# A change to a kernel

A Trainium2 kernel in raw Bass. Each change is traced through the code before it is run; then its result is given, and at the end why.

## The inputs

From the reference program:

~~~python
kernel_name = 'mk_gnn_resnorm_d2_gnn_r8_43d098'
~~~

The reference program's inputs, by name, type and shape:

~~~text
x: float32 [6250, 128]
src: int32 [100000]
dst: int32 [100000]
edge_attr_64: float32 [100000, 64]
edge_weight: float32 [100000]
L0_gnn_Wm: float32 [257, 128]
L0_gnn_bm: float32 [128]
L0_gnn_W1: float32 [256, 128]
L0_gnn_b1: float32 [128]
L0_gnn_W2: float32 [128, 128]
L0_gnn_b2: float32 [128]
L1_gnn_node_att_W: float32 [3, 128, 128]
L1_gnn_rel_att_W: float32 [3, 128, 128]
L1_gnn_rel_att_W1: float32 [3, 64, 128]
L1_gnn_rel_att_b1: float32 [3, 128]
L1_gnn_rel_att_W2: float32 [3, 128]
L1_gnn_rel_att_b2: float32 [3]
L1_gnn_node_fc_W: float32 [128, 128]
L1_gnn_node_fc_b: float32 [128]
L1_gnn_edge_fc_W: float32 [64, 64]
L1_gnn_edge_fc_b: float32 [64]
L1_gnn_out_fc_W: float32 [256, 128]
L1_gnn_out_fc_b: float32 [128]
L1_gnn_gate_W: float32 [128, 1]
L1_gnn_gate_b: float32 [1]
~~~

## The kernel

This version passes the check below. Parts that the changes do not touch are left out, as marked.

~~~python
from contextlib import ExitStack
import concourse.bass as bass
from concourse import mybir
F32 = mybir.dt.float32
I32 = mybir.dt.int32
BF16 = mybir.dt.bfloat16
F32R = mybir.dt.float32r
ALU = mybir.AluOpType
ACT = mybir.ActivationFunctionType
X = mybir.AxisListType.X
P = 128
N, E, D, DE, M = 6250, 100000, 128, 64, 3
# ... lines 13 to 15 left out
JC = 8
JP = JC * P
GJ = 4
NG = 8
IJ = GJ * NG
TAIL = 4
NBLK = -(-N // P)
# ... lines 23 to 32 left out
EP = 784
# ... lines 34 to 37 left out
MINIT = -(-(NT - TAIL * GJ) // IJ)
MAXIT = -(-(NT + -(-N // W) - TAIL * GJ) // IJ)
assert MAXIT * IJ + TAIL * GJ <= JP and NBLK == CB * NCH and NT < PAD_DST
GATE_BANKS = (7, 0, 1, 2, 3, 4)
class Count:
    def __init__(self, eng, sem, base=0):
        self.eng, self.sem, self.base, self.n = eng, sem, base, 0
    def add(self, ins):
        self.n += 1
        ins.then_inc(self.sem, 1)
        return self.n
    def wait(self, n=None):
        self.eng.wait_ge(self.sem, self.base + (self.n if n is None else n))
# ... lines 51 to 68 left out
def tensors(nc, ctx):
# ... lines 70 to 77 left out
    t["src_col"] = sb("src_col", [P, JP], I32)
# ... lines 79 to 86 left out
    t["acc"] = sb("acc", [P, 5, ACCW])
# ... lines 88 to 93 left out
class Carve:
    def __init__(self, region):
        self.region, self.at = region, 0
    def __call__(self, cols, dt=F32, parts=P):
        words = cols if dt in (F32, I32) else -(-cols // 2)
        ap = self.region[0:parts, self.at:self.at + words]
        self.at += words
        assert self.at <= self.region.shape[1], self.at
        return ap if dt == F32 else ap.bitcast(dt)
def phase_tables(nc, new_sems, t, i, d):
    with ExitStack() as ctx:
        (ld, ldw, cst, ch, stt, peS, peR, peT, cpT, flat, back, pb, bcp) = new_sems("a_loaded", "a_ws_loaded", "a_consts", "a_chain", "a_tiles_stored",
            "a_prefix_done", "a_rows_done", "a_transposed", "a_transposed_copied",
            "a_flat_stored", "a_base_moved", "a_b_product", "a_b_copied")
        jr, = new_sems.kept("a_jobs_gathered")
        ldx = new_sems("a_x_even_loaded", "a_x_odd_loaded")
        bst = new_sems("a_b_even_stored", "a_b_odd_stored")
        accf = t["acc"][:, :, :].rearrange("p a b -> p (a b)")
# ... lines 112 to 120 left out
        zero = ca(M * P)
# ... lines 122 to 129 left out
        base = ca(JC)
# ... lines 131 to 139 left out
        def _(pool):
# ... lines 141 to 145 left out
            c.add(nc.gpsimd.affine_select(out=ident[:, :], in_=ident[:, :], compare_op=ALU.not_equal, fill=1.0,
                                          base=0, pattern=[[-1, P]], channel_multiplier=1))
            c.add(nc.gpsimd.affine_select(out=upper, in_=ones, compare_op=ALU.is_gt, fill=0.0,
                                          base=0, pattern=[[1, P]], channel_multiplier=-1))
            c.add(nc.gpsimd.iota(tnum, [[P, TC]], base=0, channel_multiplier=1, allow_small_or_imprecise_dtypes=True))
            c.add(nc.gpsimd.iota(jnum, [[P, JC]], base=0, channel_multiplier=1, allow_small_or_imprecise_dtypes=True))
            c.add(nc.gpsimd.iota(t["iota_w"][:, :], [[1, W]], base=0, channel_multiplier=0,
                                 allow_small_or_imprecise_dtypes=True))
            c.add(nc.gpsimd.iota(t["iota_r"][:, :], [[1, P]], base=0, channel_multiplier=0,
                                 allow_small_or_imprecise_dtypes=True))
            c.add(nc.gpsimd.iota(t["iota_c"][:, :], [[P, NBLK]], base=0, channel_multiplier=1,
                                 allow_small_or_imprecise_dtypes=True))
            c.add(nc.gpsimd.memset(t["pick"][:, M:M + 1], 1.0))
            assert c.n == 11
            pool.wait_ge(stt, 16)
            pool.wait_ge(ch, CH_TJ)
            for k in range(JC):
                pool.indirect_dma_start(job[:, k, :], None, d["tiles"],
                                        bass.IndirectOffsetOnAxis(t["tile_of_job"][:, k:k + 1], 0)).then_inc(jr, 16)
        @block.sync
        def _(sp):
# ... lines 167 to 174 left out
            sp.wait_ge(ch, CH_REC)
            sp.dma_start(d["tiles"].rearrange("(c p) w -> p c w", p=P), rec).then_inc(stt, 16)
            sp.dma_start(d["gates"][NT // P * P:TC * P, :], zero[0:TC * P - NT // P * P, :]).then_inc(flat, 16)
            sp.dma_start(d["runs"][EC:EC + 1, :], zero[0:1, 0:P]).then_inc(flat, 16)
# ... lines 179 to 185 left out
            sp.wait_ge(ch, CH_BASE)
            sp.dma_start(d["base"].rearrange("(c p) -> c p", p=P), baseI).then_inc(back, 16)
# ... lines 188 to 196 left out
        def _(dve):
            c = Count(dve, ch)
# ... lines 199 to 205 left out
            c.link(nc.vector.scalar_tensor_tensor(real, dd, float(PAD_DST), dd, ALU.is_lt, ALU.mult))
# ... lines 207 to 213 left out
            c.add(nc.vector.tensor_tensor_scan(kcum[:, 1:TC], ones[:, 0:TC - 1], km[:, 0:TC - 1], 0.0,
                                               ALU.mult, ALU.add))
            c.link(nc.vector.reduce_sum(kall, km, X))
            assert c.n == CH_KM
# ... lines 218 to 221 left out
            c.add(nc.vector.memset(zero, 0.0))
            c.wait()
            assert c.n == CH_REC
            c.link(nc.vector.tensor_scalar(t["nit"][:, 0:1], bank[1][:, 0:1], float(NT - TAIL * GJ + IJ - 1), None, ALU.add))
# ... lines 226 to 234 left out
            assert c.n == CH_TJ
            dve.wait_ge(jr, 16 * JC)
            c.link(nc.vector.tensor_tensor(tmp8, jnum, job[:, :, START], ALU.subtract))
            c.link(nc.vector.scalar_tensor_tensor(base, tmp8, float(W), job[:, :, FIRST], ALU.mult, ALU.add))
            c.link(nc.vector.tensor_scalar(base, base, float(N), None, ALU.min))
            c.link(nc.vector.tensor_tensor(rel, job[:, :, DST:DST + P],
                                           base.unsqueeze(2).to_broadcast([P, JC, P]), ALU.subtract))
            c.link(nc.vector.tensor_tensor(linked, jnum, job[:, :, START], ALU.is_equal))
            c.link(nc.vector.scalar_tensor_tensor(linked, job[:, :, ST], 1.0, linked, ALU.subtract, ALU.mult))
            c.add(nc.vector.tensor_scalar(linkt[:, :, 0], linked, 1.0, BIG, ALU.add, ALU.mult))
            c.add(nc.vector.tensor_scalar(linkt[:, :, 1], rel[:, :, P - 1], 0.0, BIG, ALU.not_equal, ALU.mult))
            dve.wait_ge(peT, 1)
            c.add(nc.vector.tensor_copy(baseI, bank[0][0:JC, 0:P]))
            assert c.n == CH_BASE
            for n, dst in enumerate((t["src_col"], t["rel_col"])):
                for half in range(2):
                    dve.wait_ge(peT, 2 + 2 * n + half)
                    nc.vector.tensor_copy(dst[:, half * 512:half * 512 + 512],
                                          bank[2 + half][:, :]).then_inc(cpT, 1)
        @block.tensor
        def _(pe):
# ... lines 256 to 266 left out
            pe.wait_ge(ch, CH_KM)
# ... lines 268 to 270 left out
            pe.wait_ge(ch, CH_KM + 2)
# ... lines 272 to 278 left out
            pe.wait_ge(ch, CH_TJ + 3)
            nc.tensor.matmul(bank[0][0:JC, 0:P], base, ident[:, :], start=True, stop=True).then_inc(peT, 1)
            pe.wait_ge(ch, CH_BASE)
            for n, field in enumerate((job[:, :, SRC:SRC + P], rel)):
                for half in range(2):
                    if n:
                        pe.wait_ge(cpT, 2 * n - 1 + half)
                    for k in range(4):
                        last = nc.tensor.matmul(bank[2 + half][:, k * P:(k + 1) * P], field[:, half * 4 + k, :],
                                                ident[:, :], start=True, stop=True)
                    last.then_inc(peT, 1)
        @block.scalar
        def _(act):
            for c in range(NCH):
                act.wait_ge(pb, c + 1)
                if c >= 2:
                    act.wait_ge(bst[c % 2], 16 * (c // 2))
                nc.scalar.activation(bo[c % 2][:, 0:4 * P], bank[4][:, :], ACT.Copy)
                nc.scalar.activation(bo[c % 2][:, 4 * P:CN], bank[5][:, 0:CN - 4 * P], ACT.Copy).then_inc(bcp, 1)
CH_KM = 12
# ... lines 299 to 308 stand in the diff
    return eng.value_load(t["nit"][0:1, 0:1], min_val=MINIT, max_val=MAXIT)
def iterations_but_one(eng, t):
    return eng.value_load(t["nit"][0:1, 1:2], min_val=MINIT - 1, max_val=MAXIT - 1)
def gather_rows(nc, pool, t, table, idx, rows, idx_ready, rows_used, rows_turned, gathered):
    rest = iterations_but_one(pool, t)
    def group(lap, q):
        pool.wait_ge(idx_ready, lap * NG + (q + 1))
        pool.wait_ge(rows_used, lap * NG + (q + 1))
        gathers(q)
    def gathers(q):
        hold(pool)
        for j in range(GJ):
            s = q * GJ + j
            pool.indirect_dma_start(rows[:, s, :], None, table,
                                    bass.IndirectOffsetOnAxis(idx[:, s:s + 1], 0)).then_inc(gathered[q], 16)
    for q in range(NG):
        group(0, q)
    with pool.Fori(0, rest) as it:
        for q in range(NG):
            pool.wait_ge(rows_turned, it * NG + (NG + q - LAG + 1 + NG))
# ... lines 329 to 331 left out
    for q in range(TAIL):
# ... lines 333 to 335 left out
RG = 6
# ... lines 337 to 343 left out
UC = NE // 2
assert PG == 2 * UNITS and NE == 2 * UC
# ... lines 346 to 352 left out
def phase_runs(nc, new_sems, t, i, d):
    with ExitStack() as ctx:
        (ld, wld, pre, pre2, ch, ex, flg, hse, tm, ra, dt, gc, ohd, sel, cnt, has, fxi, fxd, enT, enc, enb,
         hr, hrc, gd, h1, h1c, h2, h2d, xbd, xl, owl, owp, owc, ows) = new_sems(*["b_" + n for n in (
                "tables_loaded", "weights_loaded", "fold_product", "fold_copied", "chain", "extra_chain", "flag_rows",
# ... lines 358 to 362 left out
        fg, fsc = new_sems.kept("b_fix_gathered", "b_fix_stored")
        gat = new_sems.kept(*[f"b_gathered{s}" for s in range(RG)])
        hst = new_sems(*[f"b_runs_stored{s}" for s in range(HB)])
        eld = new_sems("b_even_features_loaded", "b_odd_features_loaded")
        gst = new_sems(*[f"b_gates_stored{s}" for s in range(2)])
        cb = Carve(t["acc"][:, 2:5, :].rearrange("p a b -> p (a b)"))
# ... lines 369 to 373 left out
        idx = ca(EP, I32)
# ... lines 375 to 402 left out
        negH1 = t["acc"][:, 0, :]
        xb = t["acc"][:, 1, 0:NP].rearrange("p (b f) -> p b f", f=P)
# ... lines 405 to 413 left out
        def _(pool):
            pool.wait_ge(ld, 5 * 16)
            for g in range(PG):
                s = g % RG
                if g >= RG:
                    pool.wait_ge(ch, r_done(4 * (g - RG) + 3))
                if g >= LEASH + 2:
                    pool.wait_ge(dt, (g - LEASH) // 2)
                for j in range(GJ):
                    k = g * GJ + j
                    pool.indirect_dma_start(rows[:, s, j, :], None, d["B"],
                                            bass.IndirectOffsetOnAxis(idx[:, k:k + 1], 0)).then_inc(gat[s], 16)
# ... lines 426 to 428 left out
            pool.indirect_dma_start(fixrows, None, d["runs"],
                                    bass.IndirectOffsetOnAxis(fixI[:, 0:1], 0)).then_inc(fg, 16)
            pool.wait_ge(fxd, 1)
            pool.indirect_dma_start(d["runs"], bass.IndirectOffsetOnAxis(fixI[:, 0:1], 0), fixed, None
# ... lines 433 to 435 left out
        def _(sp):
            by_part = lambda ap, off: ap[off:off + EC].rearrange("(p k) -> p k", p=P)
            sp.dma_start(idx, by_part(i["src"], 0)).then_inc(ld, 16)
# ... lines 439 to 462 left out
            for b in range(EP // ST16):
                sp.wait_ge(ch, r_done(ST16 * b + ST16 - 1))
# ... lines 465 to 474 left out
        def _(pe):
# ... lines 476 to 571 left out
            pe.wait_ge(ch, LASTR)
# ... lines 573 to 576 left out
        def _(act):
# ... lines 578 to 584 left out
            def relus(u):
                for m in range(M):
# ... lines 587 to 590 left out
                    nc.scalar.activation(rt[u % 2][m].rearrange("p (h e) -> p h e", h=2),
                                         two(4 + n % 2 * 2, 0, G4), ACT.Relu, bias=bf[:, m:m + 1]).then_inc(ra, 1)
# ... lines 593 to 599 left out
            nc.scalar.activation(wout, bank[3][:, :], ACT.Copy, scale=1.0 / 3.0).then_inc(owc, 1)
            relus(0)
            act.wait_ge(ows, 16)
            for g in range(PG):
                u = g // 2
                if g % 2 == 0:
# ... lines 606 to 610 left out
                    nc.scalar.activation(gout[u % 2][0:2 * W, :], bank[3][0:2 * W, :], ACT.Copy).then_inc(gc, 1)
                    k, at = divmod(u + 1, UC)
                    if at == UC - 1 and k + 2 < NEC:
# ... lines 614 to 617 left out
                if 0 <= c < NC4 and off == 0:
# ... lines 619 to 622 left out
                    nc.scalar.activation(hrep[:, 0:n], bank[0][:, 0:n], ACT.Copy).then_inc(hrc, 1)
                if 0 <= c < NC4 and off == 2:
                    z, n = widths(c)
                    act.wait_ge(h1, c + 1)
                    nc.scalar.activation(negH1[:, c * G4:c * G4 + n], bank[2][:, 0:n], ACT.Identity, bias=nhb1, scale=-1.0
# ... lines 628 to 632 left out
        def _(dve):
            c = Count(dve, ex)
# ... lines 635 to 644 left out
            c.add(nc.vector.tensor_tensor(pen, cross, single, ALU.mult))
            c.add(nc.vector.tensor_scalar(scr, dF[:, 0:EP], dF[:, 0:1], 0.0, ALU.is_equal, ALU.add, accum_out=fix))
            c.link(nc.vector.tensor_scalar(rst, rst, -BIG, None, ALU.mult))
            nc.vector.scalar_tensor_tensor(fixI, t["iota_c"][:, 0:1], float(EP), fix, ALU.mult, ALU.add
# ... lines 649 to 657 left out
            c.add(nc.vector.tensor_scalar(nhb1, hb1, -1.0, None, ALU.mult))
            c.link(nc.vector.tensor_scalar(total, t["iota_c"][:, :], t["iota_c"][:, 0:1], None, ALU.subtract))
            c.link(nc.vector.memset(side[0:1, 0:1], -1.0))
            for n in range(2):
                c.add(nc.vector.tensor_scalar(mine[n], total, side[:, 2 * n:2 * n + 1], -1.0, ALU.subtract, ALU.mult))
            dve.wait_ge(pre, 2)
            c.add(nc.vector.tensor_scalar(crossrow, bank[2][:, 0:P], 1.0, BIG, ALU.subtract, ALU.mult))
            c.link(nc.vector.tensor_scalar(penrow, bank[2][:, P:2 * P], 1.0, BIG, ALU.subtract, ALU.mult))
            nc.vector.memset(scr[:, 0:1], 0.0).then_inc(pre2, 1)
            def extra(g):
# ... lines 668 to 671 left out
                if 0 <= b < NBLK and off == 0:
                    count(b)
# ... lines 674 to 682 left out
            def step(k):
                s, j = k // GJ % RG, k % GJ
                if j == 0:
                    dve.wait_ge(gat[s], 64 * (k // (GJ * RG) + 1))
                nc.vector.scalar_tensor_tensor(rows[:, s, j, :], wwb, wgt[:, k:k + 1], rows[:, s, j, :],
                                               ALU.mult, ALU.add).then_inc(ch, 1)
            def run(k):
# ... lines 690 to 693 left out
                dve.wait_ge(ch, 2 * k + 1)
                n = HB * ST16
                nc.vector.scalar_tensor_tensor(H[:, k % n, :], H[:, (k - 1) % n, :], rst[:, k:k + 1], rows[:, s, j, :],
                                               ALU.add, ALU.max).then_inc(ch, 1)
            def mark_owner(b):
# ... lines 699 to 701 left out
                nc.vector.scalar_tensor_tensor(oh[b % 2], t["iota_r"][:, :], mine[0][:, b:b + 1], later,
                                               ALU.is_ge, ALU.mult).then_inc(ohd, 1)
            def count(b):
# ... lines 705 to 709 left out
            def has_edges():
                dve.wait_ge(cnt, NBLK)
                dve.wait_ge(has, 1)
                c.link(nc.vector.scalar_tensor_tensor(total, cp[:, 0, :], float(EP), cp[:, 1, :], ALU.mult, ALU.add))
# ... lines 714 to 717 left out
                c.link(nc.vector.scalar_tensor_tensor(prev, cp[:, 0, :], float(EP), cp[:, 1, :], ALU.mult, ALU.add))
                c.link(nc.vector.tensor_tensor(t["has_n"][:, :], total, prev, ALU.is_gt))
                nc.vector.scalar_tensor_tensor(total, total, -float(1 + EC), t["has_n"][:, :], ALU.add, ALU.mult
# ... lines 721 to 723 left out
            def part_of_dst(k):
# ... lines 725 to 728 left out
                nc.vector.scalar_tensor_tensor(G[:, 0:n], bank[1][:, 0:n], bm, hrep[:, 0:n], ALU.add, ALU.mult
# ... lines 730 to 755 left out
def hold(eng):
    eng.nop(nofuse=True)
def blocks_view(bank, a, z):
    return bank[:, 0:(z - a) * P].rearrange("p (b f) -> p b f", f=P)
def phase_nodes0(nc, new_sems, t, i, d):
    with ExitStack() as ctx:
        (wld, ert, erc, p1, mx, p2, va, ask, root, sh, ln, xt, xtc, hp, hpc, gt, st, ch) = new_sems(*["n_" + n for n in (
                "weights_loaded", "rows_turned", "rows_copied", "hidden_product", "hidden_bounded", "out_product",
                "x_added", "root_asked", "root_done", "shift_done", "normed", "x1_turned", "x1_copied", "h_rows",
                "h_rows_copied", "gates_turned", "eps", "chain")])
        jgs, = new_sems.kept("n_gates_gathered")
        x1s = new_sems("n_x1_even_stored", "n_x1_odd_stored")
        hst = new_sems("n_h_even_stored", "n_h_odd_stored")
        gat = new_sems.kept(*[f"n_rows_gathered{c}" for c in range(NC4)])
        ca = region(nc, ctx, "n_region", 8190)
        cb = Carve(t["acc"][:, 2:5, :].rearrange("p a b -> p (a b)"))
# ... lines 772 to 783 left out
        negH1 = t["acc"][:, 0, :]
        xb = t["acc"][:, 1, 0:NP].rearrange("p (b f) -> p b f", f=P)
# ... lines 786 to 807 left out
        def _(pool):
            for b in range(NBLK):
                if b % 4 == 0 and b // 4 >= 3:
                    pool.wait_ge(ert, b // 4 - 2)
                pool.indirect_dma_start(ends[:, b, :], None, d["runs"],
                                        bass.IndirectOffsetOnAxis(t["end_idx"][:, b:b + 1], 0)).then_inc(gat[b // 4], 16)
            for k in range(JC):
                pool.indirect_dma_start(jg[:, k, :, :].rearrange("p m e -> p (m e)"), None, d["gates"][0:TC * P, :],
                                        bass.IndirectOffsetOnAxis(t["tile_of_job"][:, k:k + 1], 0)).then_inc(jgs, 16)
        @block.tensor
        def _(pe):
            pe.wait_ge(wld, 5 * 16)
            def turn_rows(c):
                z, n = widths(c)
                pe.wait_ge(gat[c], 16 * z)
# ... lines 823 to 876 left out
        def _(act):
            act.wait_ge(wld, 5 * 16)
            act.wait_ge(st, 1)
            def copy_rows(c):
# ... lines 881 to 884 left out
                nc.scalar.activation(aggT[c % 2][:, 0:n], bank[c % 2][:, 0:n], ACT.Copy).then_inc(erc, 1)
            def square_root(c):
                z, n = widths(c)
                act.wait_ge(ask, c + 1)
                nc.scalar.activation(std[c % 2][:, 0:z], mv[c % 2][:, 0:z, 1], ACT.Sqrt, bias=eps).then_inc(root, 1)
            def norm(c):
# ... lines 891 to 895 left out
                for k in range(z):
                    last = nc.scalar.activation(x1[c % 2][:, k, :], v[c % 2][:, k, :], ACT.Identity,
                                                bias=nmean[c % 2][:, k:k + 1], scale=std[c % 2][:, k:k + 1])
                last.then_inc(ln, 1)
            def copy_x1(c):
                z, n = widths(c)
                act.wait_ge(xt, c + 1)
                nc.scalar.activation(x1T[:, c * G4:c * G4 + n], bank[4][:, 0:n], ACT.Copy).then_inc(xtc, 1)
# ... lines 904 to 912 left out
        def _(dve):
            c_ = Count(dve, ch)
# ... lines 915 to 938 left out
            def shift(c):
# ... lines 940 to 942 left out
                nc.vector.scalar_tensor_tensor(nmean[c % 2][:, 0:z], mv[c % 2][:, 0:z, 0], -1.0, std[c % 2][:, 0:z],
                                               ALU.mult, ALU.mult).then_inc(sh, 1)
# ... lines 945 to 953 left out
                    last = nc.vector.tensor_tensor(to, H[:, :, :, 0:P],
                                                   fcbr.unsqueeze(1).unsqueeze(1).to_broadcast([P, 2, 2, P]), ALU.add)
                else:
                    nc.vector.tensor_copy(gate, H[:, 0, 0:z, P])
                    last = nc.vector.tensor_tensor(to[:, 0, 0:z, :], H[:, 0, 0:z, 0:P],
                                                   fcbr.unsqueeze(1).to_broadcast([P, z, P]), ALU.add)
                last.then_inc(hpc, 1)
            assert all(widths(c)[0] in (1, 2, 4) for c in range(NC4))
            for n in range(-3, NC4 + 2):
                if 0 <= n + 2 < NC4:
                    bound_hidden(n + 2)
                if 0 <= n + 1 < NC4:
                    stats_of(n + 1)
                if 0 <= n - 2 < NC4:
                    copy_h_rows(n - 2)
                if 0 <= n + 1 < NC4:
                    shift(n + 1)
def one_hot(nc, t, table, col, out):
    rel = table[:, bass.ds(col, GJ)].unsqueeze(2).to_broadcast([P, GJ, W])
# ... lines 973 to 983 stand in the diff
        bl = new_sems(*[f"d_bases_loaded{k}" for k in range(NG // 2)])
        ca = region(nc, ctx, "d_region", 9588)
        rows = ca(IJ * P).rearrange("p (s f) -> p s f", f=P)
        idx = ca(IJ, I32)
        bases = ca(IJ, I32)
        hs = [ca(G4) for _ in range(2)]
        win = [ca(P) for _ in range(2)]
        relr = ca(NG * P).rearrange("p (s e) -> p s e", s=NG)
        links = ca(2 * JP + 2, BF16)
        pen, low, PT = ([ca(P) for _ in range(2)] for _ in range(3))
        oh = ca(GJ * W).rearrange("p (j w) -> p j w", j=GJ)
        wts = [ca(GJ * 4 * W).rearrange("p (j k w) -> p j k w", j=GJ, k=4) for _ in range(2)]
        pre = Carve(wts[0].rearrange("p j k w -> p (j k w)"))
        fc, fcb, gb2 = pre(P), pre(1), pre(M)
        sel, selpen, vals, lnk = ([ca(9) for _ in range(2)] for _ in range(4))
        fwd = ca(8)
        ref, rp = ([ca(1) for _ in range(2)] for _ in range(2))
        fac = [ca(1) for _ in range(4)]
        wI = ca(2, I32)
        wcol, jcol, wneg = ca(1), ca(1), ca(1)
        blk = ca(GJ)
        start = ca(18)
        bank, banks = t["psum"], t["banks"]
        TURNED, SCORES, WEIGHTS, BOUNDS = bank[0], bank[1], bank[2], bank[3]
        ident, pick = t["ident"], t["pick"]
        acc = t["acc"]
        U = [bank[k].rearrange("p (k j w) -> p k j w", k=4, j=GJ) for k in (4, 6)]
        Z = [bank[k][:, 0:P] for k in (5, 7)]
        UZ = [banks[:, k:k + 2, :].rearrange("p b n -> p (b n)")[:, 0:5 * P]
              .rearrange("p (k j w) -> p k j w", k=5, j=GJ) for k in (4, 6)]
# ... lines 1014 to 1026 stand in the diff
            return q // NG + 1
        @block.gpsimd
        def _(pool):
            for n, (s, per) in enumerate([(tp, 1), (hc, 1), (wn, 1), (sT, 1), (pn, 1), (mn, 1), (sl, 1), (vv, 1),
                                          (rf, 1), (ex, 1), (fa, 1), (pt, 1), (wt, 1), (bw, 1), (ug, 1), (ad, GJ)]):
                nc.gpsimd.memset(start[:, n:n + 1], 0.0).then_inc(s, per * CREDIT)
            gather_rows(nc, pool, t, d["h"], idx, rows, idxr, ug, tp, gat)
        @block.sync
        def _(sp):
            sp.dma_start(gb2, i["b2"].partition_broadcast(P)).then_inc(pwl, 16)
            sp.dma_start(fc, i["fc"]).then_inc(pwl, 16)
# ... lines 1038 to 1044 stand in the diff
                sp.dma_start(relr[:, half * h:half * (h + 1), :].rearrange("p s e -> p (s e)"),
                             d["rel"][:, bass.ds(it * (NG * P) + half * h * P, half * P)].unsqueeze(1)
                             .to_broadcast([GJ, W, half * P])).then_inc(rl[h], 16)
            def load_bases(it, k):
                sp.wait_ge(ad, it * (NG * GJ) + (2 * (k + 1) - NG + CREDIT) * GJ)
                hold(sp)
                sp.dma_start(bases[0:1, 2 * k * GJ:2 * (k + 1) * GJ],
                             d["base"].rearrange("(a n) -> a n", a=1)[:, bass.ds(it * IJ + 2 * k * GJ, 2 * GJ)]
                             ).then_inc(bl[k], 16)
            with sp.Fori(0, nit) as it:
                for h in range(2):
                    load_rel(it, h)
                    load_bases(it, 2 * h)
                    load_bases(it, 2 * h + 1)
            load_rel(nit, 0)
            load_bases(nit, 0)
            load_bases(nit, 1)
            sp.wait_ge(rl[0], nit * 16 + 16)
            sp.wait_ge(rl[1], nit * 16)
            for k in range(NG // 2):
                sp.wait_ge(bl[k], nit * 16 + (16 if k < TAIL // 2 else 0))
            hold(sp)
        @block.tensor
        def _(pe):
            pe.wait_ge(pwl, 3 * 16)
            for c in range(NC4):
                z, n = widths(c)
                if c >= 2:
                    pe.wait_ge(hcc, c - 1)
                nc.tensor.matmul(bank[5 + c % 2][:, 0:n], fc, t["hT"][:, c * G4:c * G4 + n], start=True, stop=True
                                 ).then_inc(hcp, 1)
            pe.wait_ge(hcc, NC4)
            pe.wait_ge(gsd, 2 * M)
            def turn_rows(it, q):
                s = q % NG
                pe.wait_ge(gat[s], it * 64 + 64 * lap(q))
                pe.wait_ge(hc, it * NG + (q - 1 + 1 + CREDIT))
                for j in range(GJ):
                    last = nc.tensor.transpose(TURNED[:, j * P:(j + 1) * P], rows[:, s * GJ + j, :], ident[:, :])
                last.then_inc(tp, 1)
            def scores(it, q):
                pe.wait_ge(hc, it * NG + (q + 1 + CREDIT))
                pe.wait_ge(wn, it * NG + (q + 1 + CREDIT))
                pe.wait_ge(mn, it * NG + (q - 1 + 1 + CREDIT))
# ... lines 1089 to 1091 left out
                last.then_inc(sT, 1)
            def spread(it, q):
                pe.wait_ge(mn, it * NG + (q + 1 + CREDIT))
                pe.wait_ge(sl, it * NG + (q + 1 + CREDIT))
                pe.wait_ge(rf, it * NG + (q - 1 + 1 + CREDIT))
                nc.tensor.matmul(BOUNDS[:, 0:8], vals[q % 2][:, 8:9].to_broadcast([P, P]), sel[q % 2][:, 0:8],
                                 start=True, stop=True).then_inc(vv, 1)
            def turn_weights(it, q):
                pe.wait_ge(ex, it * NG + (q + 1 + CREDIT))
                pe.wait_ge(wt, it * NG + (q - 1 + 1 + CREDIT))
                nc.tensor.transpose(WEIGHTS[:, 0:P], PT[q % 2], ident[:, :]).then_inc(pt, 1)
            def sums(it, q):
                s = q % NG
                pe.wait_ge(wt, it * NG + (q + 1 + CREDIT))
                pe.wait_ge(bw, it * NG + (q + 1 + CREDIT))
                pe.wait_ge(ad, it * (NG * GJ) + (q - 2 + 1 + CREDIT) * GJ)
# ... lines 1108 to 1113 left out
                last.then_inc(ug, 1)
            def group(it, q, end):
                if q + 4 < end:
                    turn_rows(it, q + 4)
                if 0 <= q + 3 < end:
                    scores(it, q + 3)
                if 0 <= q + 2 < end:
                    spread(it, q + 2)
                if 0 <= q + 1 < end:
                    turn_weights(it, q + 1)
                if q >= 0:
                    sums(it, q)
            over_groups(pe, group)
        @block.scalar
        def _(act):
            act.wait_ge(pwl, 3 * 16)
            for s, b in enumerate(GATE_BANKS):
                m, half = s // 2, s % 2
                nc.scalar.activation(t["gate_col"][:, m, half * 512:half * 512 + 512], bank[b][:, :], ACT.Sigmoid,
                                     bias=gb2[:, m:m + 1]).then_inc(gsd, 1)
            for c in range(NC4):
                z, n = widths(c)
                act.wait_ge(hcp, c + 1)
                nc.scalar.activation(t["hT"][:, c * G4:c * G4 + n], bank[5 + c % 2][:, 0:n], ACT.Identity, bias=fcb
                                     ).then_inc(hcc, 1)
            act.wait_ge(gsd, 2 * M)
            act.wait_ge(hcc, NC4)
            nc.scalar.activation(t["gate_col"][:, :, :], t["gate_col"][:, :, :], ACT.Exp).then_inc(gsd, 1)
            act.wait_ge(zero, 2)
            for k in range(2, 5):
                nc.scalar.activation(acc[:, k, :], acc[:, 0, 0:1].to_broadcast([P, ACCW]), ACT.Exp, bias=start[:, 17:18]
                                     ).then_inc(zero, 1)
            def copy_rows(it, q):
                act.wait_ge(tp, it * NG + (q + 1 + CREDIT))
                act.wait_ge(sT, it * NG + (q - 2 + 1 + CREDIT))
                nc.scalar.activation(hs[q % 2], TURNED, ACT.Copy, scale=-1.0).then_inc(hc, 1)
            def windows(it, q):
                act.wait_ge(bl[q % NG // 2], it * 16 + 16 * lap(q))
                hold(act)
                base = group_bases(nc, bases, mybir.EngineType.Activation, q)
                act.wait_ge(sT, it * NG + (q - 2 + 1 + CREDIT))
                hold(act)
                for j in range(GJ):
# ... lines 1157 to 1162 stand in the diff
                act.wait_ge(mn, it * NG + (q - 2 + 1 + CREDIT))
                nc.scalar.activation(pen[q % 2], relr[:, s, :], ACT.Square, bias=wneg, scale=ROOT).then_inc(pn, 1)
            def copy_weights(it, q):
                act.wait_ge(pt, it * NG + (q + 1 + CREDIT))
                act.wait_ge(ug, it * NG + (q - 2 + 1 + CREDIT))
                nc.scalar.activation(wts[q % 2][:, :, 0, :], WEIGHTS[:, 0:P].rearrange("p (j w) -> p j w", j=GJ),
                                     ACT.Copy).then_inc(wt, 1)
            def weigh(it, q):
# ... lines 1171 to 1177 stand in the diff
                if q + 4 < end:
# ... lines 1179 to 1186 stand in the diff
        @block.vector
        def _(dve):
            c = Count(dve, ch)
            nc.vector.tensor_copy(idx, t["src_col"][:, 0:IJ]).then_inc(idxr, NG)
            c.add(nc.vector.tensor_copy(wI[:, 0:1], t["iota_c"][:, 0:1]))
            c.link(nc.vector.memset(vals[1], BIG))
            c.add(nc.vector.tensor_single_scalar(wI[:, 1:2], wI[:, 0:1], 5, ALU.arith_shift_right))
            c.link(nc.vector.tensor_copy(jcol, t["iota_c"][:, 0:1]))
            c.link(nc.vector.tensor_single_scalar(wI[:, 0:1], wI[:, 0:1], W - 1, ALU.bitwise_and))
            c.add(nc.vector.tensor_copy(wcol, wI[:, 0:1]))
            c.link(nc.vector.tensor_copy(jcol, wI[:, 1:2]))
            c.link(nc.vector.tensor_scalar(blk, t["iota_r"][:, 0:GJ], jcol, None, ALU.is_equal))
            for s in range(2):
                c.add(nc.vector.scalar_tensor_tensor(sel[s][:, 0:8:2], wcol.to_broadcast([P, GJ]), 0.0, blk,
                                                     ALU.is_equal, ALU.mult))
                c.add(nc.vector.memset(sel[s][:, 8:9], 1.0))
            c.add(nc.vector.tensor_scalar(wneg, wcol, -ROOT, None, ALU.mult))
            c.link(nc.vector.memset(start[:, 17:18], -BIG))
            for k in range(2):
                nc.vector.memset(acc[:, k, :], 0.0).then_inc(zero, 1)
            dve.wait_ge(zero, 5)
            dve.wait_ge(lk, 16)
            dve.wait_ge(gsd, 2 * M + 1)
            def lowest(it, q):
                dve.wait_ge(sT, it * NG + (q + 1 + CREDIT))
                dve.wait_ge(pn, it * NG + (q + 1 + CREDIT))
                dve.wait_ge(ex, it * NG + (q - 2 + 1 + CREDIT))
                dve.wait_ge(vv, it * NG + (q - 2 + 1 + CREDIT))
                dve.wait_ge(rf, it * NG + (q - 2 + 1 + CREDIT))
                hold(dve)
                nc.vector.tensor_tensor_reduce(low[q % 2], pen[q % 2], SCORES[:, 0:P], 1.0, BIG * 0.5,
                                               ALU.add, ALU.min, vals[q % 2][:, 8:9]).then_inc(mn, 1)
            def picks(it, q):
                s = q % NG
                dve.wait_ge(rl[s // (NG // 2)], it * 16 + 16 * lap(q))
# ... lines 1222 to 1228 stand in the diff
                dve.wait_ge(bw, it * NG + (q - 1 + 1 + CREDIT))
                one_hot(nc, t, t["rel_col"], col, oh).then_inc(ohs, 1)
                dve.wait_ge(ohs, it * NG + (q + 1))
                nc.vector.tensor_tensor(
# ... lines 1233 to 1248 stand in the diff
                                                     fwd[:, ::-1], BIG, ALU.add, ALU.min))
# ... lines 1250 to 1268 stand in the diff
                        dve.wait_ge(ad, at + j)
# ... lines 1270 to 1280 stand in the diff
                    picks(it, q + 3)
                if 0 <= q + 1 < end:
# ... lines 1283 to 1290 stand in the diff
def phase_nodes1(nc, new_sems, t, i, d, out):
    with ExitStack() as ctx:
        (wld, zl, zt, zr, gs, cf, pr, sa, sd, pm, rl, va, ask, root, ln, ms, mx, st, ch) = new_sems(*["g_" + n for n in (
            "weights_loaded", "sums_loaded", "sums_turned", "sums_inverted", "gate", "coefficients", "products",
            "scaled_by_act", "scaled_by_dve", "products_joined", "relu_done", "rest_added", "root_asked", "root_done",
            "normed", "mix_started", "mixed", "eps", "chain")])
        hl = new_sems(*[f"g_h_loaded{s}" for s in range(3)])
        ost = new_sems("g_even_stored", "g_odd_stored")
        ca = region(nc, ctx, "g_region", 7000)
        K = 1 + M
        w = ca(K * P)
        ob = ca(P, parts=1)
        gb, eps = ca(1), ca(1)
        gate, cu, chh, cx = (ca(NBLK) for _ in range(4))
        zrow = [ca(P) for _ in range(2)]
        rz = ca(K * NBLK).rearrange("p (k b) -> p k b", k=K)
        cb = Carve(t["hT"][:, :])
        v3 = lambda ap: ap.rearrange("p (b f) -> p b f", f=P)
        h, x1 = ([v3(cb(G4)) for _ in range(3)] for _ in range(2))
        sA, sB, r, v = ([v3(ca(G4)) for _ in range(2)] for _ in range(4))
# ... lines 1311 to 1316 left out
        acc = t["acc"]
# ... lines 1318 to 1322 left out
        def _(sp):
            for k in range(K):
                sp.dma_start(zrow[k // 2][k % 2 * NBLK:(k % 2 + 1) * NBLK, :],
                             acc[k:k + 1, 4, 0:NP].rearrange("p (b e) -> p b e", e=P)).then_inc(zl, 16)
# ... lines 1327 to 1346 left out
        def _(pool):
            pool.wait_ge(cf, 1)
            for c in range(NC4):
# ... lines 1350 to 1353 left out
                nc.gpsimd.tensor_tensor(h[s][:, 0:z, :], h[s][:, 0:z, :], col(chh), ALU.mult).then_inc(ms, 1)
                nc.gpsimd.tensor_tensor(x1[s][:, 0:z, :], x1[s][:, 0:z, :], col(cx), ALU.mult).then_inc(ms, 1)
# ... lines 1356 to 1358 left out
        def _(pe):
            def products(c):
# ... lines 1361 to 1366 left out
                for b in range(z):
                    blk = slice((4 * c + b) * P, (4 * c + b + 1) * P)
                    for k in range(K):
                        last = nc.tensor.matmul(bank_of(c, b, k), acc[:, k, blk], w[:, k * P:(k + 1) * P],
                                                start=True, stop=(k > 0))
                        if k == 0:
                            nc.tensor.matmul(bank_of(c, b, 0), acc[0:1, 4, blk], ob, start=False, stop=True)
# ... lines 1374 to 1383 left out
        def _(act):
            act.wait_ge(wld, 3 * 16)
            nc.scalar.activation(gate, t["gate_n"][:, :], ACT.Sigmoid, bias=gb).then_inc(gs, 1)
            act.wait_ge(st, 1)
            act.wait_ge(zr, 1)
            def scale(c):
# ... lines 1390 to 1393 left out
                for b in range(z):
                    for k, to in ((0, sA), (1, sB)):
                        last = nc.scalar.activation(to[c % 2][:, b, :], bank_of(c, b, k), ACT.Copy,
                                                    scale=rz[:, k, 4 * c + b:4 * c + b + 1])
                last.then_inc(sa, 1)
            def relu(c):
# ... lines 1400 to 1403 left out
                for k in range(z):
                    last = nc.scalar.activation(r[c % 2][:, k, :], sA[c % 2][:, k, :], ACT.Relu,
                                                scale=cu[:, 4 * c + k:4 * c + k + 1])
                last.then_inc(rl, 1)
            def square_root(c):
                z, n = widths(c)
                act.wait_ge(ask, c + 1)
                nc.scalar.activation(std[c % 2][:, 0:z], mv[c % 2][:, 0:z, 1], ACT.Sqrt, bias=eps).then_inc(root, 1)
            scale(0)
            act.wait_ge(cf, 1)
            for c in range(NC4):
                if c + 1 < NC4:
                    scale(c + 1)
# ... lines 1417 to 1419 left out
        def _(dve):
            c_ = Count(dve, ch)
            nc.vector.memset(eps, EPS).then_inc(st, 1)
            dve.wait_ge(zt, 1)
            c_.link(nc.vector.tensor_scalar(rz, bank[7][:, 0:K * NBLK].rearrange("p (k b) -> p k b", k=K), 0.5, None,
                                            ALU.max))
            nc.vector.reciprocal(rz, rz).then_inc(zr, 1)
            dve.wait_ge(gs, 1)
            c_.link(nc.vector.tensor_tensor(cu, gate, t["has_n"][:, :], ALU.mult))
            c_.add(nc.vector.tensor_tensor(chh, gate, cu, ALU.subtract))
            c_.add(nc.vector.tensor_scalar(cx, gate, -1.0, 2.0, ALU.mult, ALU.add))
# ... lines 1431 to 1433 left out
            def join(c):
                z, n = widths(c)
                dve.wait_ge(sa, c + 1)
                for k, to in ((2, sA), (3, sB)):
                    for b in range(z):
                        last = nc.vector.scalar_tensor_tensor(to[c % 2][:, b, :], bank_of(c, b, k),
                                                              rz[:, k, 4 * c + b:4 * c + b + 1], to[c % 2][:, b, :],
                                                              ALU.mult, ALU.add)
# ... lines 1442 to 1458 left out
            def norm(c):
# ... lines 1460 to 1464 left out
                for k in range(z):
                    last = nc.vector.tensor_scalar(y[c % 2][:, k, :], v[c % 2][:, k, :], mv[c % 2][:, k, 0:1],
                                                   std[c % 2][:, k:k + 1], ALU.subtract, ALU.mult)
# ... lines 1468 to 1474 left out
def build(nc, i, out):
    def dram(name, shape, dt=F32):
        return nc.dram_tensor("d_" + name, shape, dt).ap()
    d = dict(tiles=dram("tiles", [TC * P, TW]), B=dram("src_product", [NP, P]),
             runs=dram("runs", [EC + 1, P]),
             base=dram("base", [JP], I32), gates=dram("gates", [JP, M * P]),
             wout=dram("wout", [P, (1 + M) * P]),
             x1=dram("x1", [NC4, P, G4]), h=dram("h", [NP, P]), rel=dram("rel", [GJ, JP * P // GJ]), link=dram("link", [2 * JP], BF16))
    new_sems = Semaphores(nc)
    with ExitStack() as ctx:
        t = tensors(nc, ctx)
        phase_tables(nc, new_sems, t, i, d)
        new_sems.phase_over()
        phase_runs(nc, new_sems, t, i, d)
        new_sems.phase_over()
        phase_nodes0(nc, new_sems, t, i, d)
        new_sems.phase_over()
        phase_edges(nc, new_sems, t, i, d)
        new_sems.phase_over()
        phase_nodes1(nc, new_sems, t, i, d, out)
def kernel(x, src, dst, edge_attr_64, edge_weight, L0_gnn_Wm, L0_gnn_bm, L0_gnn_W1, L0_gnn_b1, L0_gnn_W2, L0_gnn_b2,
# ... lines 1496 to 1506 left out
    arrays = dict(
# ... lines 1508 to 1510 left out
        xT=a(np.concatenate([a(x), np.zeros((NP - N, D), f32)]).T),
        xrow=a(np.concatenate([a(x), np.zeros((NP - N, D), f32)]).reshape(NBLK, P, D).transpose(1, 0, 2).reshape(P, NBLK * D)),
# ... lines 1513 to 1525 left out
    return r.results[0]["out"][:N]
~~~

## The check

Each version is built for the chip and then run in the instruction-level simulator with its race detector on. The run must end, and the outputs must be finite and agree with the reference within bounds. A version can fail by a data race, a semaphore race, a deadlock, NaN or inf, wrong values, a read of memory that it has not written, or a refusal by the build. The simulator fills memory that was never written with NaN and refuses most reads of bytes that still belong to an earlier tile.

## Change 1, to the kernel above

~~~diff
--- before.py
+++ after.py
@@ -299,10 +299,10 @@
 CH_REC = CH_KM + 3 + 1
 CH_TJ = CH_REC + 3 + 2 + JC + 1
 CH_BASE = CH_TJ + 8 + 1
-def group_bases(nc, ring, eng_type, q):
+def group_bases(nc, ring, eng_type, q, count=GJ):
     at = q % NG * GJ
     _, v = nc.values_load_multi_w_load_instructions(
-        ring[0:1, at:at + GJ], engines=[eng_type], min_val=0, max_val=N,
+        ring[0:1, at:at + count], engines=[eng_type], min_val=0, max_val=N,
         skip_runtime_bounds_check_because="the table's entries are held to at most N when it is made")
     return v
 def iterations(eng, t):
@@ -973,11 +973,11 @@
     return nc.vector.tensor_tensor(out, t["iota_w"][:, :].unsqueeze(1).to_broadcast([P, GJ, W]), rel, ALU.is_equal)
 def phase_edges(nc, new_sems, t, i, d):
     with ExitStack() as ctx:
-        (zero, idxr, tp, hc, wn, sT, pn, mn, sl, lkp, vv, rf, ex, fa, pt, wt, bw, ohs, res, rz, pwl, hcp, hcc, gsd, ug, ad, sc, ch) = new_sems(
+        (zero, idxr, tp, hc, wn, sT, pn, mn, sl, lkp, vv, rf, ex, fa, pt, wt, bw, ohs, res, pwl, rpd, hcp, hcc, gsd, ug, ad, sc, ch) = new_sems(
             *["d_" + n for n in (
                 "zeroed", "idx_ready", "rows_turned", "rows_copied", "windows_copied", "scores", "penalty", "lowest",
                 "picks", "links_picked", "bounds_spread", "reference", "exp_done", "factor_done", "weights_turned",
-                "weights_copied", "gate_weights", "one_hot", "rescaled", "total_rescaled", "fc_loaded", "h_columns", "h_columns_copied", "gates_done", "sums", "windows_added", "scan_chain", "chain")])
+                "weights_copied", "gate_weights", "one_hot", "rescaled", "fc_loaded", "carried_reference", "h_columns", "h_columns_copied", "gates_done", "sums", "windows_added", "scan_chain", "chain")])
         gat = new_sems.kept(*[f"d_gathered{q}" for q in range(NG)])
         rl = new_sems("d_rel_of_first_half_loaded", "d_rel_of_last_half_loaded")
         lk, = new_sems("d_links_loaded")
@@ -1014,13 +1014,15 @@
         block = ctx.enter_context(nc.Block())
         CREDIT = NG
         LEAD = 4
+        half = NG // 2
+        assert TAIL == half
         def over_groups(eng, body):
             for q in range(-LEAD, 0):
-                body(0, q, NG + NG)
+                body(0, q, NG)
             last = iterations_but_one(eng, t)
             with eng.Fori(0, last) as it:
                 for q in range(NG):
-                    body(it, q, NG + NG + LEAD)
+                    body(it, q, NG + NG)
             for q in range(NG + TAIL):
                 body(last, q, NG + TAIL)
         def lap(q):
@@ -1038,7 +1040,6 @@
             sp.dma_start(fcb, i["fcb"]).then_inc(pwl, 16)
             sp.dma_start(links[:, 0:2 * JP], d["link"].partition_broadcast(P)).then_inc(lk, 16)
             nit = iterations(sp, t)
-            half = NG // 2
             def load_rel(it, h):
                 sp.wait_ge(rf, it * NG + (half * (h + 1) - NG + CREDIT))
                 hold(sp)
@@ -1157,6 +1158,21 @@
                     last = nc.scalar.activation(win[q % 2][:, j * W:(j + 1) * W], t["hT"][:, bass.ds(base[j], W)],
                                                 ACT.Copy)
                 last.then_inc(wn, 1)
+            def link_values(it, q):
+                act.wait_ge(rf, it * NG + (q - 2 + 1 + CREDIT))
+                act.wait_ge(fa, it * NG + (q - 2 + 1 + CREDIT))
+                nc.scalar.activation(lnk[q % 2], links[:, bass.ds(it * (NG * 8) + q * 8, 9)], ACT.Copy
+                                     ).then_inc(lkp, 1)
+            def rescale(it, q):
+                act.wait_ge(bl[q % NG // 2], it * 16 + 16 * lap(q))
+                hold(act)
+                base = group_bases(nc, bases, mybir.EngineType.Activation, q, 1)
+                act.wait_ge(fa, it * NG + (q + 1 + CREDIT))
+                act.wait_ge(ad, it * (NG * GJ) + (q + CREDIT) * GJ)
+                w = acc[0:1, 4, bass.ds(base[0], 1)]
+                nc.scalar.activation(w, w, ACT.Copy, scale=fac[q % 4][0:1, :]).then_inc(res, 1)
+                w = acc[:, 0, bass.ds(base[0], 1)]
+                nc.scalar.activation(w, w, ACT.Copy, scale=fac[q % 4]).then_inc(res, 1)
             def penalty(it, q):
                 s = q % NG
                 act.wait_ge(rl[s // (NG // 2)], it * 16 + 16 * lap(q))
@@ -1171,7 +1187,10 @@
                 act.wait_ge(rf, it * NG + (q + 1 + CREDIT))
                 act.wait_ge(pt, it * NG + (q - 2 + 1 + CREDIT))
                 nc.scalar.activation(PT[q % 2], low[q % 2], ACT.Exp, bias=ref[q % 2], scale=-1.0).then_inc(ex, 1)
-                act.wait_ge(ad, it * (NG * GJ) + (q - 4 + 1 + CREDIT) * GJ)
+                act.wait_ge(lkp, it * NG + (q + 1))
+                nc.scalar.activation(rp[q % 2], lnk[q % 2][:, 0:1], ACT.Identity, bias=vals[(q - 1) % 2][:, 7:8]
+                                     ).then_inc(rpd, 1)
+                act.wait_ge(rpd, it * NG + (q + 1))
                 nc.scalar.activation(fac[q % 4], rp[q % 2], ACT.Exp, bias=vals[q % 2][:, 0:1], scale=-1.0
                                      ).then_inc(fa, 1)
             def group(it, q, end):
@@ -1179,8 +1198,12 @@
                     copy_rows(it, q + 4)
                     windows(it, q + 4)
                     penalty(it, q + 4)
+                if 0 <= q + 3 < end:
+                    link_values(it, q + 3)
                 if 0 <= q + 1 < end:
                     copy_weights(it, q + 1)
+                if q >= 0:
+                    rescale(it, q)
                 if 0 <= q + 2 < end:
                     weigh(it, q + 2)
             over_groups(act, group)
@@ -1222,7 +1245,6 @@
                 dve.wait_ge(vv, it * NG + (q - 2 + 1 + CREDIT))
                 nc.vector.scalar_tensor_tensor(sel[q % 2][:, 1:9:2], relr[:, s, P - 1:P].to_broadcast([P, GJ]), wcol,
                                                blk, ALU.is_equal, ALU.mult).then_inc(sl, 1)
-                nc.vector.tensor_copy(lnk[q % 2], links[:, bass.ds(it * (NG * 8) + q * 8, 9)]).then_inc(lkp, 1)
             def gate_weights(it, q):
                 col = it * IJ + q * GJ
                 dve.wait_ge(ug, it * NG + (q - 2 + 1 + CREDIT))
@@ -1233,16 +1255,15 @@
                     wts[q % 2][:, :, 1:4, :], oh.unsqueeze(2).to_broadcast([P, GJ, M, W]),
                     t["gate_col"][:, :, bass.ds(col, GJ)].rearrange("p m j -> p j m").unsqueeze(3)
                     .to_broadcast([P, GJ, M, W]), ALU.mult).then_inc(bw, 1)
-            PER = 4
+            PER = 3
             def references(it, q):
                 s, a, b = q % NG, q % 2, (q - 1) % 2
                 cc = Count(dve, sc, it * (NG * PER) + q * PER)
                 dve.wait_ge(vv, it * NG + (q + 1 + CREDIT))
-                dve.wait_ge(fa, it * NG + (q - 2 + 1 + CREDIT))
+                dve.wait_ge(fa, it * NG + (q - 1 + 1 + CREDIT))
                 dve.wait_ge(rf, it * NG + (q - 1 + 1 + CREDIT))
                 dve.wait_ge(lkp, it * NG + (q + 1))
                 cc.add(nc.vector.tensor_scalar(selpen[a], sel[a], -BIG, BIG, ALU.mult, ALU.add))
-                cc.add(nc.vector.tensor_tensor(rp[a], vals[b][:, 7:8], lnk[a][:, 0:1], ALU.add))
                 cc.link(nc.vector.tensor_tensor_scan(fwd, lnk[a][:, 0:8], BOUNDS[:, 0:8], vals[b][:, 7:8],
                                                      ALU.add, ALU.min))
                 cc.link(nc.vector.tensor_tensor_scan(vals[a][:, 0:8][:, ::-1], lnk[a][:, 1:9][:, ::-1],
@@ -1250,19 +1271,15 @@
                 hold(dve)
                 nc.vector.tensor_tensor_reduce(selpen[a], vals[a], selpen[a], 1.0, BIG * 0.5, ALU.add, ALU.min,
                                                ref[a]).then_inc(rf, 1)
+            two_bases = []
             def add_windows(it, q):
-                dve.wait_ge(bl[q % NG // 2], it * 16 + 16 * lap(q))
-                hold(dve)
-                base = group_bases(nc, bases, mybir.EngineType.DVE, q)
+                if q % 2 == 0:
+                    dve.wait_ge(bl[q % NG // 2], it * 16 + 16 * lap(q))
+                    hold(dve)
+                    two_bases[:] = group_bases(nc, bases, mybir.EngineType.DVE, q, 2 * GJ)
+                base = two_bases[q % 2 * GJ:(q % 2 + 1) * GJ]
                 at = it * (NG * GJ) + (q + CREDIT) * GJ
-                dve.wait_ge(fa, it * NG + (q + 1 + CREDIT))
-                dve.wait_ge(ad, at)
-                w = acc[:, 0, bass.ds(base[0], 1)]
-                nc.vector.tensor_scalar(w, w, fac[q % 4], None, ALU.mult).then_inc(res, 1)
-                w = acc[0:1, 4, bass.ds(base[0], 1)]
-                nc.vector.tensor_scalar(w, w, fac[q % 4][0:1, :], None, ALU.mult).then_inc(rz, 1)
-                dve.wait_ge(res, it * NG + (q + 1))
-                dve.wait_ge(rz, it * NG + (q + 1))
+                dve.wait_ge(res, it * (2 * NG) + 2 * (q + 1))
                 dve.wait_ge(ug, it * NG + (q + 1 + CREDIT))
                 for j in range(GJ):
                     if j:
@@ -1270,11 +1287,12 @@
                     w = acc[:, :, bass.ds(base[j], W)]
                     nc.vector.tensor_tensor(w, w, UZ[q % 2][:, :, j, :], ALU.add).then_inc(ad, 1)
             def next_indices(it, q):
-                s = q % NG
-                dve.wait_ge(gat[s], it * 64 + 64 * lap(q))
+                s = q % NG * GJ
+                for k in range(half):
+                    dve.wait_ge(gat[q % NG + k], it * 64 + 64 * lap(q))
                 hold(dve)
-                nc.vector.tensor_copy(idx[:, s * GJ:(s + 1) * GJ],
-                                      t["src_col"][:, bass.ds(it * IJ + (q * GJ + IJ), GJ)]).then_inc(idxr, 1)
+                nc.vector.tensor_copy(idx[:, s:s + half * GJ],
+                                      t["src_col"][:, bass.ds(it * IJ + (q * GJ + IJ), half * GJ)]).then_inc(idxr, half)
             def group(it, q, end):
                 if 0 <= q + 3 < end:
                     lowest(it, q + 3)
@@ -1283,8 +1301,8 @@
                     gate_weights(it, q + 1)
                 if 0 <= q + 2 < end:
                     references(it, q + 2)
-                if 0 <= q + 3 < end - NG:
-                    next_indices(it, q + 3)
+                if q % half == 0 and 0 <= q < end - NG:
+                    next_indices(it, q)
                 if q >= 0:
                     add_windows(it, q)
             over_groups(dve, group)
~~~

### Trace

1. Hunks, in the diff's order.
   - `group_bases` gains `count=GJ`, the width of the `ring` slice.
   - Semaphore `rz` goes, `rpd` comes ("carried_reference").
   - `half = NG // 2` moves up, with `assert TAIL == half`. The ends in `over_groups` become NG and NG + NG.
   - SP loses its own `half`.
   - ACT gains `link_values` (writes `lnk`, reads `links`, increments `lkp`) and `rescale` (reads `bases`, rewrites `acc` columns, increments `res` twice).
   - `weigh` loses its `ad` wait and now makes `rp` on ACT, with `rpd`.
   - ACT's `group` calls the two new functions.
   - DVE loses the `lnk` copy from `picks`. PER goes from 4 to 3, and the `references` wait on `fa` tightens from q-2 to q-1.
   - `add_windows` loads eight bases at even q and waits on `res`, no longer on `fa` or `rz`. `next_indices` works by half laps.

2. Semaphore names. The tuple reads `ohs, res, pwl, rpd, hcp`, and the strings read "one_hot", "rescaled", "fc_loaded", "carried_reference", "h_columns". They pair up. Neither `rpd` nor `res` is among the sixteen that Pool credits. Their waits, `it * NG + (q + 1)` and `it * (2 * NG) + 2 * (q + 1)`, carry no CREDIT, so they agree.

3. Loop ends. In the prologue q = -4..-1 and end = 8, so q+4 ≤ 3 passes. In the body end = 16 and q+4 ≤ 11 passes. In the last part end = 12, so q = 8 stops q+4. `next_indices` runs at q = 0 and 4 in the body (q < 8), at q = 0 in the last part (q < 4), and never in the prologue. Lap 1 receives indices for groups 0..3 and then 4..7, and the tail receives its four.

4. Can `next_indices` block? At q = 4, DVE waits for `gat[4..7]` ≥ 64. `add_windows(3)` has already waited for `ug` of group 3. PE issues `turn_rows(q + 4)`, which waits for `gat[7]`, before `sums(3)`, so these gathers have landed. `idxr` then goes from 12 to 16, and Pool's lap 1 group 7 needs 16. Overwriting `idx` comes after the gathers that read it. No block is seen here. Lines 329 to 331 are left out and nothing is drawn from them.

5. Eight bases at even q. `at` is 0, 8, 16 or 24, so the slice ends at 32 or below. Groups q and q+1 share `bl[q % NG // 2]`, so one wait covers both. SP overwrites the pair only after `ad` counts group 2k+1. That add waits on `res`, which comes after ACT's load of the base in `rescale`. The ring stays safe.

6. `rescale` and `acc`. At q, ACT waits `ad >= it * 32 + (q + 8) * 4`, meaning all adds through q-1. DVE adds group q only after `res` reaches 2(q+1). The two engines therefore alternate on `acc`. For q = 0, ACT itself wrote `acc[:, 4, :]` with Exp and waited only `zero` 2. However, `fa` of group 0 follows `rf` of group 0, which DVE issues after `dve.wait_ge(zero, 5)`. That path is ordered. An in-place ACT copy on SBUF with a `[P, 1]` scale is a legal form.

7. `fac[q % 4]` without the `ad` wait in `weigh`. `weigh(q+4)` is issued at step q+2. At step q+1, `rescale(q+1)` waits for the adds of group q, which followed `res` of group q, so both readers of `fac[q % 4]` have finished. The removed wait is replaced.

8. `rp` and `vals`. `weigh(q)` reads `vals[(q - 1) % 2][:, 7:8]` after `rf` of q. `references(q+1)` rewrites that buffer after `fa` of q. Overwriting `vals` is held back by exactly the tightened wait. `rp` to `fac` on ACT goes through `rpd`, which closes the same-engine read after write. PER = 3 matches selpen plus two scans.

9. Deadlock check for a middle step. DVE step q needs `fa(q+1)` from ACT step q-1. That step first runs `rescale(q-1)`, needing adds through q-2, finished in DVE step q-2. DVE's `add_windows(q)` needs `rescale(q)` in ACT step q, ahead of `weigh(q+2)`. `link_values(q+3)` needs `rf(q+1)` from DVE step q-1. No cycle appears.

10. `link_values` reads `links`; who orders that read after the write? The writer is SP: `sp.dma_start(links[:, 0:2 * JP], d["link"].partition_broadcast(P)).then_inc(lk, 16)`. The only wait on `lk` among the printed lines is `dve.wait_ge(lk, 16)`. It used to stand before DVE's copy to `lnk`. The copy has moved to ACT and the wait has not.
    - ACT's setup waits are `pwl` 48, `hcp`, `gsd`, `hcc` and `zero` 2. The `zero` increments come from DVE's two memsets, which precede the `lk` wait.
    - `pwl` counts gb2, fc and fcb only.

11. Could an earlier ACT wait carry `lk` indirectly? `link_values(0, 0)` runs at step -3. Its own waits are `rf >= 7` and `fa >= 7`, both met by the credit of 8 from Pool.
    - Steps -4 and -3 also run `copy_rows(0..1)`, `windows(0..1)` and `penalty(0..1)`.
    - `copy_rows` waits `tp` 9 and 10 from PE. PE's `turn_rows` waits `gat` and `hc`, after `hcc` and `gsd`; none come from DVE after its `lk` wait.
    - `sT` 7 and 8 and `mn` 7 and 8 are credit.
    - The `rl[0]` and `bl[0]` waits are for later SP loads. `load_rel` and `load_bases` wait on `rf` and `ad`, not on `lk`.
    - `link_values(1)` at step -2 needs `rf` 8, again credit. Only `link_values(2)`, with `rf` 9, falls behind DVE's `lk` wait.
    So ACT's first two reads of `links` are unordered with the DMA write.

12. Weighing. The links load is issued early, so its bytes will probably be present when ACT reads them, and values would likely be right. The missing order itself is certain on every schedule, and the race detector should meet it as ACT's `links` read against SP's DMA write. Unwritten bytes (NaN or a refused read) are the less likely face of the same fault. Everything else traced closes. The forecast is a data race on `links`.

Verdict before the run: it fails with a data race (chance of passing: 7 in 100).

### Result

The version failed with a data race.

~~~text
RaceCondition: Single-core race (core 0)
READ(d_region) without proper synchronization with prior op WRITE(d_region) that updates d_links_loaded to 16, but this READ only waited on d_links_loaded >= 0. The prior op is SDMA packets on HWDGE queue of SP (qSPDynamicHW) engines 0,1,2,3,4,5,6,7,8,9,10,11,12,13,14,15 (#136 on engine 0).
Prior Instruction I-11477 :  SP DMACopy out=[dt.bfloat16@d_region_set+12928:[[19176, 128], [1, 2048]]] in=[dt.bfloat16@d_link_set:[[0, 128], [1, 2048]]] queue=qSPDynamicHW mode=Copy oob_is_err=True cce_op=AluOpType.bypass single_packet=False ant_dge_precooked=True  update:S[d_links_loaded]+=16
Current Instruction I-12475 : ACT Activation wait:S[d_factor_done]>=7 out=[dt.float32@d_region_set+9463:[[9588, 128], [1, 9]]] in=[dt.bfloat16@d_region_set+12928:[[19176, 128], [1, 9]], 0, 1, 0] func=ActivationFunctionType.Copy  update:S[d_links_picked]++1
~~~

## Trying a fix

Steps 10 and 11 found it: the prior WRITE is SP's load of `links` into `d_region`, I-12475 is the copy in `link_values`, and its printed wait, `d_factor_done` >= 7, is credit. ACT therefore stands at `d_links_loaded` >= 0 and needs 16 before its first read.

~~~diff
--- before.py
+++ after.py
@@ -1142,4 +1142,5 @@
             nc.scalar.activation(t["gate_col"][:, :, :], t["gate_col"][:, :, :], ACT.Exp).then_inc(gsd, 1)
             act.wait_ge(zero, 2)
+            act.wait_ge(lk, 16)
             for k in range(2, 5):
                 nc.scalar.activation(acc[:, k, :], acc[:, 0, 0:1].to_broadcast([P, ACCW]), ACT.Exp, bias=start[:, 17:18]
~~~

ACT now waits for all 16 increments of the one `links` load before `over_groups`, so every `link_values` read follows the write. SP issues that load ahead of its loop, with no printed wait on ACT there, so no cycle is expected. No space or count changes. The remaining risk is a fault hidden behind this early stop, in `rescale`, the half-lap indices or the shared bases; the order traced through `res`, `ad`, `fa` and `idxr` holds. Chance of passing: 88 in 100.

The patched version passed the check.

The pass confirms that `act.wait_ge(lk, 16)` cures the fault in the simulator; the patched version was not run on a chip. The wait also holds ACT's three `ACT.Exp` fills of `acc`, which do not read `links`, so it orders more than the reads need. `dve.wait_ge(lk, 16)` stays, though DVE now reads `lnk` after `lkp` and could do without it.

## Why change 1 failed

In this kernel a reader of `links` must be ordered after the full increment of 16 of the load, directly or through a chain; the message and the Trainium skill's DMA page both rest on this. Before the change, DVE's `dve.wait_ge(lk, 16)` stood ahead of DVE's own copy of `links`.

A chip can be harmed too: the engines are independent, and nothing holds ACT's first read until the load lands.

The trace in hindsight. Steps 10 and 11 decided it: the copy moved to ACT and the `lk` wait stayed on DVE.

Step 11 is false at "Only `link_values(2)`, with `rf` 9, falls behind DVE's `lk` wait" and at "ACT's first two reads". At q = -2 ACT runs `penalty(2)` before `link_values(1)`. Its `mn` wait is 2 - 2 + 1 + 8 = 9, so it needs DVE's `lowest(0)`, which follows `dve.wait_ge(lk, 16)`. Only the first read is unordered, the one the message names.

The pass of the patched version bears out, for the simulator, what steps 4 to 9 concluded on index refills, shared bases, `res`, `fac`, `vals` and deadlock; no hunk was run alone. Step 4 left lines 329 to 331 unseen.

To carry over. When a read of a DMA-loaded buffer moves to another engine, check that the new reader is still ordered after the load's full increment, by its own wait or through a chain. Evaluate every wait that the new engine passes before its first read, also those in other functions, since initial credits may satisfy a wait without ordering the read after the load.
